# A change to a kernel

A Trainium2 kernel in raw Bass. Each change is traced through the code before it is run; then its result is given, and at the end why.

## The kernel

This version passes the check below. Parts that the changes do not touch are left out, as marked.

~~~python
import itertools
from contextlib import ExitStack
import numpy as np
import concourse.bass as bass
from concourse import mybir
F32 = mybir.dt.float32
F32R = mybir.dt.float32r
BF16 = mybir.dt.bfloat16
I32 = mybir.dt.int32
ALU = mybir.AluOpType
ACT = mybir.ActivationFunctionType
P = 128
B, T, D = 16, 512, 128
NB = T // P
H = 16
NG = 4
GH = H // NG
D0 = 64
D1 = D // H
HID = 384
NHID = HID // P
M1, IN1 = 64, 16
NE = M1 * IN1 // P
EPS = 1e-5
RING = 8
NEG = -1e30
DEQ = 1.0 / 127.0
RES = {}
_at = 0
for _name, _n in [("ident", P), ("wkv", P), ("vs", P), ("maskq", T), ("maskk", P), ("onehot", NG * 32), ("lowmask", 2),
                  ("bqk", 2 * NG), ("bqk_low", 2 * NG), ("wv", P), ("bv", P), ("wp", P), ("bp", P), ("win", P),
                  ("bin", 1), ("w1", NE), ("b1", NE), ("w2", NE * 32), ("b2", 1), ("wo1", P), ("bout", P)]:
    RES[_name] = (_at, _at + _n)
    _at += _n
NRES = _at
STG = {"wq": (0, 1024), "qk": (1024, 2048), "sel": (2048, 3072), "exp": (3072, 4096)}
NSTG = 4096
ST2 = {"nullsel": (0, 1024), "null": (1024, 1088)}
NST2 = 1088
KOFF = (0, 512, 896, 1152)
SPANS = [(slice(P * kb, P * kb + P), slice(P * kb, T), slice(*o)) for kb, o in enumerate(((0, 512), (0, 384), (0, 256), (256, 512)))]
def kw(kb):
    return T - P * kb
def steps(text):
    return [tuple(int(x) if x.isdigit() else x for x in word.split(".")) for word in text.split()]
FIRST = steps("""
    ln.0 nx.0 xt.0 kv prep0.0 gate.0 prep0.1 up.0 gate.1 vs up.1 prep0.2 sm.0.0.0 sm.0.0.1 sm.0.1.0 sm.0.0.2 sm.0.1.1
    prep0.3 sm.0.1.2 sm.0.2.0 sm.0.2.1 sm.0.3.0 sm.0.3.1 sm.0.2.2 sm.0.3.2 max.0.0 gate.2 up.2 sm.0.4.0 mt.0.0
    sm.0.5.0 sm.0.4.1 sm.0.6.0 sm.0.5.1 down sm.0.4.2 sm.0.6.1 sm.0.7.0 st.0.0.0 st.0.1.0 st.0.0.1 st.0.1.1 st.0.0.2
    st.0.1.2 st.0.2.0 prep0.4 sm.0.5.2 st.0.3.0 sm.0.7.1 st.0.2.1 st.0.3.1 sm.0.6.2 st.0.2.2 sm.0.7.2 max.0.1 st.0.3.2
    av0.0.0 mt.0.1 av0.0.1 av0.1.0 den.0 av0.1.1 prep0.5 sm.0.8.0 st.0.4.0 st.0.5.0 st.0.4.1 sm.0.9.0 st.0.5.1
    sm.0.8.1 st.0.4.2 st.0.5.2 prep0.6 sm.0.9.1 st.0.6.0 sm.0.8.2 st.0.7.0 st.0.6.1 sm.0.9.2 sm.0.10.0 sm.0.11.0
    st.0.7.1 sm.0.10.1 st.0.6.2 sm.0.10.2 sm.0.11.1 st.0.7.2 sm.0.11.2 max.0.2 prep0.7 sm.0.12.0 sm.0.13.0 av0.2.0
    mt.0.2 av0.2.1 av0.3.0 den.1 av0.3.1 sm.0.12.1 st.0.8.0 st.0.9.0 sm.0.14.0 sm.0.12.2 st.0.8.1 st.0.9.1 st.0.8.2
    st.0.9.2 sm.0.13.1 sm.0.14.1 st.0.10.0 sm.0.15.0 st.0.11.0 sm.0.13.2 sm.0.15.1 st.0.10.1 st.0.11.1 sm.0.14.2
    st.0.10.2 sm.0.15.2 st.0.11.2 av0.4.0 max.0.3 mt.0.3 av0.4.1 av0.5.0 den.2 av0.5.1 st.0.12.0 st.0.13.0 st.0.12.1
    st.0.13.1 st.0.12.2 st.0.13.2 st.0.14.0 st.0.15.0 av0.6.0 st.0.14.1 st.0.15.1 st.0.14.2 st.0.15.2 av0.6.1 av0.7.0
    den.3 av0.7.1 denc
""")
BOTH = steps("""
# ... lines 61 to 78 left out
LAST = steps("""
# ... lines 80 to 86 left out
SUMS = 7
LEADS = {"kv": 0, "prep0": 0, "s1": 1, "prep1": 1}
LATE = {stp for stp in LAST}
def flow_order():
    order = [(stp, 0) for stp in FIRST]
    for i in range(1, B):
        order += [(stp, i - (stp in LATE)) for stp in BOTH]
    return order + [(stp, B - 1) for stp in LAST]
class Flow:
# ... lines 96 to 100 left out
        for stp, i in order:
# ... lines 102 to 122 left out
    def _plan(self, i, name):
        return self.unit[name[0] if isinstance(name[0], tuple) else name, i]
    def bank(self, i, *name):
        return self.banks[self._plan(i, name)[0]]
    def filled(self, i, *name):
        return self.bank_filled[self._plan(i, name)[0]]
    def drained(self, i, *name):
        return self.bank_drained[self._plan(i, name)[0]]
    def at(self, i):
        return (lambda *name: self.bank(i, *name), lambda *name: self.filled(i, *name), lambda *name: self.drained(i, *name))
    def nth(self, i, *name):
        return self._plan(i, name)[1] + 1
    def after(self, i, *name):
        return self._plan(i, name)[1] + 2
    def distinct(self, i, own, *names):
        last = {}
        for name in names:
            b, k = self.unit[name, i]
            if b != self.unit[own, i][0] and k >= self.unit[last.get(b, name), i][1]:
                last[b] = name
        return last.values()
def two_layers(nc, x_d, res_d, stg_d, st2_d, wout_d, wg_d, wu_d, wd_d, out_d):
    with ExitStack() as ctx:
        def sb(name, shape, dt=F32):
            return ctx.enter_context(nc.sbuf_tensor(name, shape, dt))
        def sem(name):
            return ctx.enter_context(nc.semaphore(name))
# ... lines 150 to 155 left out
        wout = sb("wout", [P, H // 2, P])
        wdown = sb("wdown", [P, NHID, P])
        null_out = sb("null_out", [P, P])
        ident_b, maskk_b = sb("ident_b", [P, P], BF16), sb("maskk_b", [P, P], BF16)
        half_neg = sb("half_neg", [P, NB])
        x_t, xn = sb("x_t", [P, NB, D]), sb("xn", [P, NB, D])
        x1_t = sb("x1_t", [P, NB, D])
        stats, mv, var_e, rstd = sb("stats", [P, NB, 6]), sb("mv", [P, NB, 2]), sb("var_e", [P, NB]), sb("rstd", [P, NB])
        xf = sb("xf", [P, T])
        x_lead = sb("x0_lead", [P, T], F32R), sb("x1_lead", [P, T], F32R)
        x_rest = sb("x0_rest", [P, T], F32R), sb("x1_rest", [P, T], F32R)
        k_lead, k_rest = sb("k_lead", [P, T], F32R), sb("k_rest", [P, 2, T], F32R)
        v0, s_null = sb("v0", [P, NB, D0]), sb("s_null", [P, H, NB])
        q_rest, cut1 = sb("q_rest", [P, 2, T], F32R), sb("cut1", [P, T], F32R)
        q_two, q_max = sb("q_two", [P, RING, T], F32R), sb("q_max", [P, RING, T], F32R)
        q1_st, k1_st = sb("q1_st", [P, 2, T], F32R), sb("k1_st", [P, 2, T], F32R)
        o0, o1 = sb("o0", [P, H // 2, T]), sb("o1", [P, NG, T])
        probs = sb("probs0", [P, GH, 1280]), sb("probs1", [P, GH, 1280])
        v1 = sb("v1", [P, NB, H * (D1 + 1) + 32 - (D1 + 1)])
        rowmax = sb("rowmax0", [P, 2 * GH, NB]), sb("rowmax1", [P, 2 * GH, NB])
        max_parts = sb("max_parts0", [P, 2, 2 * GH * NB]), sb("max_parts1", [P, 2, 2 * GH * NB])
        max_t = sb("max_t0", [2 * GH * NB, 2, P], F32R), sb("max_t1", [2 * GH * NB, 2, P], F32R)
        p_arg, p_null = sb("p_arg", [P, H, NB]), sb("p_null", [P, H, NB])
        den_s = sb("den_s", [P, T])
        den_t, rec = sb("den_t", [P, H, NB]), sb("rec", [P, H, NB])
        rt_in = sb("rt_in", [P, NB, P])
        rt_r, rt_f = cut1, sb("rt_f", [P, T])[:]
        gated0, f1 = sb("gated0", [P, T]), sb("f1", [P, T])
        hg, hidden, pieces = f1, o1[:, 0:NHID], o1
        th = att_t = den_s
        s_parts, att = cut1[:], xn[:].rearrange("p n (h d) -> p n h d", h=H)
        g1 = xf
        rec1 = sb("rec1", [P, 2, H])
        banks = [ctx.enter_context(nc.psum_tensor(f"bank{n}", [P, T], F32)) for n in range(8)]
        stage = probs[0][:].rearrange("p h c -> p (h c)")
        stage2 = o0[:].rearrange("p h c -> p (h c)")
        stage_i = o1[:].rearrange("p h c -> p (h c)").bitcast(I32)
        def R(name):
            return res[:, RES[name][0]:RES[name][1]]
        ident = R("ident")
        counts = {}
        def counting(name, per, step=1, base=0):
            s = sem(name)
            counts[s.name] = per, step, base
            return s
        def count(i, s, n):
            per, step, base = counts[s.name]
            return (i * per + n + base) * step
        bank_filled = [sem(f"bank{n}_filled") for n in range(8)]
        bank_drained = [sem(f"bank{n}_drained") for n in range(8)]
        x_loaded, x_reloaded = counting("x_loaded", 1, 16), counting("x_reloaded", 1, 16)
        out_stored = counting("out_stored", 1, 16, 1)
        var_made = counting("var0_made", 1), counting("var1_made", 1)
        rstd_made = counting("rstd0_made", 1), counting("rstd1_made", 1)
        xn_made = counting("xn0_made", 1), counting("xn1_made", 1)
        x1_made, out_made = counting("x1_made", 1), counting("out_made", 1)
        lead_made = sem("lead0_made"), sem("lead1_made")
        parts_made = counting("parts0_made", NG), counting("parts1_made", NG)
        q_top = [counting(f"q_top{n}", 5 * H // 8, 16) for n in range(4)]
        q_rows = counting("q_rows", H, 16)
        q1_rows = counting("q1_rows", NG * GH, 16)
        p_arg_made, p_null_made = counting("p_arg_made", NG), counting("p_null_made", NG)
        probs_used = counting("probs_used", NG)
        rt_made = counting("rt_made", 1)
        th_made = counting("th0_made", NHID + 1), counting("th1_made", 1)
        dve_chain = sem("dve_chain0"), sem("dve_chain1")
        passed = sem("passed")
        loads, setup_v, setup_p, setup_g, setup_b = sem("loads"), sem("setup_v"), sem("setup_p"), sem("setup_g"), sem("setup_b")
        flow = Flow(flow_order(), banks, bank_filled, bank_drained)
        nth, after = flow.nth, flow.after
        block = ctx.enter_context(nc.Block())
        @block.sync
        def _(sp):
            sp.dma_start(res[:], res_d).then_inc(loads, 16)
            sp.dma_start(stage[:, 0:NSTG], stg_d).then_inc(loads, 16)
            sp.dma_start(stage2[:, 0:NST2], st2_d).then_inc(loads, 16)
            sp.dma_start(wout[:], wout_d.rearrange("(c p) n -> p c n", p=P)).then_inc(loads, 16)
            sp.dma_start(stage_i[:, 0:HID], wg_d).then_inc(loads, 16)
            sp.dma_start(stage_i[:, HID:2 * HID], wu_d).then_inc(loads, 16)
            sp.dma_start(stage_i[:, 2 * HID:3 * HID].rearrange("p (c n) -> p c n", c=NHID),
                         wd_d.rearrange("(c p) n -> p c n", p=P)).then_inc(loads, 16)
            xv = x_d.rearrange("b (n p) d -> b p n d", p=P)
            ov = out_d.rearrange("b (n p) d -> b p n d", p=P)
            sp.dma_start(x_t[:], xv[0]).then_inc(x_loaded, 16)
            for stp, i in flow.order:
                bank, filled, drained = flow.at(i)
                kind = stp[0]
                if kind == "xt" and stp[1] == 0:
                    sp.wait_ge(xn_made[0], count(i, xn_made[0], 1))
                    sp.sem_inc(passed, 1)
                    if i + 1 < B:
                        sp.dma_start(x_t[:], xv[i + 1]).then_inc(x_loaded, 16)
                elif kind == "lt":
                    sp.wait_ge(out_stored, count(i, out_stored, 0))
                    sp.sem_inc(passed, 1)
                    sp.dma_start(x1_t[:], xv[i]).then_inc(x_reloaded, 16)
                elif kind == "prep0":
                    p = stp[1]
                    r, made = 2 * p % RING, q_top[p % 4]
                    rest = q_rest[:, p % 2, :].bitcast(F32)
                    up, low = slice(0, D0), slice(D0, P)
                    sp.wait_ge(lead_made[0], flow.lead[stp, i])
                    sp.sem_inc(passed, 1)
                    sp.dma_start(q_two[up, r, :].bitcast(F32), q_max[up, r, :].bitcast(F32)).then_inc(made, 16)
                    sp.dma_start(q_two[low, r + 1, :].bitcast(F32), q_max[low, r, :].bitcast(F32)).then_inc(made, 16)
                    sp.wait_ge(drained(stp), after(i, stp))
                    sp.sem_inc(passed, 1)
                    sp.dma_start(q_two[low, r, :].bitcast(F32), rest[up]).then_inc(made, 16)
                    sp.dma_start(q_two[up, r + 1, :].bitcast(F32), rest[low]).then_inc(made, 16)
                    sp.dma_start(q_max[low, r + 1, :].bitcast(F32), q_max[low, r, :].bitcast(F32)).then_inc(made, 16)
                elif kind == "mt":
                    layer, g = stp[1:]
                    src = max_t[layer][:, g % 2, :].bitcast(F32)
                    sp.wait_ge(drained(stp), after(i, stp))
                    sp.sem_inc(passed, 1)
                    if layer == 0:
                        for j in range(GH):
                            r, top = (GH * g + j) % RING, (0 if j % 2 else D0)
                            sp.dma_start(q_max[top:top + 2, r, :].bitcast(F32), src[8 * j:8 * j + 8]).then_inc(q_rows, 16)
                    else:
                        for j in range(GH):
                            sp.dma_start(q1_st[32 * j + 24:32 * j + 26, g % 2, :].bitcast(F32),
                                         src[8 * j:8 * j + 8]).then_inc(q1_rows, 16)
                elif kind == "proj":
                    sp.wait_ge(out_made, count(i, out_made, 1))
                    sp.sem_inc(passed, 1)
                    sp.dma_start(ov[i], x1_t[:]).then_inc(out_stored, 16)
            sp.wait_ge(out_stored, 16 * (B + 1))
            sp.wait_ge(x_loaded, 16 * B)
        @block.gpsimd
        def _(pool):
            ones = v1[:, :, 0:H * (D1 + 1)].rearrange("p n (h c) -> p n h c", h=H)[:, :, :, D1]
            for b in range(8):
                pool.sem_inc(bank_drained[b], 1)
            pool.sem_inc(out_stored, 16)
            nc.gpsimd.memset(half_neg[:], -0.5).then_inc(setup_g, 1)
            nc.gpsimd.memset(q_max[:].bitcast(F32), 0.0).then_inc(setup_g, 1)
            nc.gpsimd.memset(k_rest[:].bitcast(F32), 0.0).then_inc(setup_g, 1)
            nc.gpsimd.memset(rt_in[:], 0.0).then_inc(setup_g, 1)
            nc.gpsimd.memset(v1[:], 0.0).then_inc(setup_g, 1)
            pool.wait_ge(setup_g, 5)
            nc.gpsimd.memset(k_rest[D0:D0 + 2, 0, :].bitcast(F32), -1.0).then_inc(setup_g, 1)
            pool.wait_ge(setup_g, 6)
            nc.gpsimd.memset(k_rest[0:2, 1, :].bitcast(F32), -1.0).then_inc(setup_g, 1)
            pool.wait_ge(setup_g, 7)
            nc.gpsimd.memset(ones, 1.0).then_inc(setup_g, 1)
            pool.wait_ge(setup_g, 8)
            def rstd_of(i, layer):
                pool.wait_ge(var_made[layer], count(i, var_made[layer], 1))
                nc.gpsimd.tensor_tensor(rstd[:], var_e[:], half_neg[:], ALU.pow).then_inc(rstd_made[layer], 1)
            for stp, i in flow.order:
                if stp[0] == "ln":
                    rstd_of(i, stp[1])
        @block.scalar
        def _(act):
            def copy(out, in_):
                return nc.scalar.activation(out, in_, ACT.Copy)
            act.wait_ge(loads, 16 * 7)
            act.wait_ge(setup_v, 1)
            act.wait_ge(setup_g, 8)
            for stp, i in flow.order:
                bank, filled, drained = flow.at(i)
                kind = stp[0]
                if kind == "xt":
                    act.wait_ge(filled(stp), nth(i, stp))
                    ps = bank(stp)
                    copy(xf[:], ps[:])
                    copy(x_lead[stp[1]][:], ps[:]).then_inc(lead_made[stp[1]], 1)
                elif kind == "kv":
                    act.wait_ge(filled(stp), nth(i, stp))
                    ps = bank(stp)
                    copy(k_lead[:], ps[:]).then_inc(lead_made[0], 1)
                elif kind == "prep0":
                    act.wait_ge(filled(stp), nth(i, stp))
                    ps = bank(stp)
                    copy(q_max[:, 2 * stp[1] % RING, :], ps[:]).then_inc(lead_made[0], 1)
                elif kind == "prep1":
                    g = stp[1]
                    for n, which in enumerate("qk"):
                        act.wait_ge(filled("prep1", which, g), nth(i, "prep1", which, g))
                        ps = bank("prep1", which, g)
# ... lines 337 to 343 left out
                elif kind == "mt":
# ... lines 345 to 348 left out
                    if layer == 0:
                        if g == 0 and i >= 1:
                            act.wait_ge(rt_made, count(i - 1, rt_made, 1))
                        act.wait_ge(p_arg_made, count(i, p_arg_made, g + 1))
                        nc.scalar.activation(p_null[:, GH * g:GH * g + GH, :], p_arg[:, GH * g:GH * g + GH, :],
                                                              ACT.Exp, scale=D0 ** -0.5).then_inc(p_null_made, 1)
                elif kind == "st" and stp[1] == 0:
                    h, u = stp[2:]
                    if u == 0 and (i >= 1 or h >= GH):
                        act.wait_ge(probs_used, count(i, probs_used, h // GH))
                    a, b = ((0, 512), (512, 896), (896, 1280))[u]
                    act.wait_ge(filled(stp), nth(i, stp))
# ... lines 361 to 385 left out
                elif kind == "av0" and stp[2] == 1:
                    p = stp[1]
                    act.wait_ge(filled("av0", p), nth(i, "av0", p))
                    copy(o0[:, p, :], bank("av0", p)[:]).then_inc(drained("av0", p), 1)
                elif kind == "denc":
                    if i >= 1:
                        act.wait_ge(out_made, count(i - 1, out_made, 1))
                    act.wait_ge(filled("den"), nth(i, "den"))
                    ps = bank("den")
# ... lines 395 to 429 left out
        def _(dve):
# ... lines 431 to 433 left out
            def setup(ins):
                nonlocal n
                n += 1
                ins.then_inc(setup_b, 1)
                dve.wait_ge(setup_b, n)
            def stg(name):
                return stage[:, STG[name][0]:STG[name][1]]
            def cut_weights(lead, rest, full):
                setup(v.tensor_copy(lead, full))
                setup(v.tensor_tensor(rest, full, lead.bitcast(F32), ALU.subtract))
# ... lines 444 to 448 left out
            setup(v.tensor_copy(maskk_b[:], R("maskk")))
# ... lines 450 to 452 left out
                setup(v.tensor_reduce(R("vs")[:, D0 + h:D0 + h + 1], gated0[:, 0:D0], mybir.AxisListType.X, ALU.add))
# ... lines 454 to 460 left out
            setup(v.tensor_copy(null_out[:], banks[0][:, 0:P]))
            v.tensor_copy(gated0[:, 0:1], ident[:, 0:1]).then_inc(setup_v, 1)
            chained = itertools.count(1), itertools.count(1)
            for stp, i in flow.order:
                bank, filled, drained = flow.at(i)
                kind = stp[0]
                if kind == "ln":
                    if stp[1] == 0:
                        dve.wait_ge(x_loaded, count(i, x_loaded, 1))
                    layer = stp[1]
                    for n in range(NB):
# ... lines 472 to 478 left out
                    dve.wait_ge(dve_chain[layer], next(chained[layer]))
                    v.tensor_scalar(var_e[:], mv[:, :, 1], EPS, None, ALU.add).then_inc(var_made[layer], 1)
                elif kind == "nx":
                    layer = stp[1]
                    dve.wait_ge(rstd_made[layer], count(i, rstd_made[layer], 1))
                    if layer == 1 and i + 1 < B:
                        dve.wait_ge(flow.filled(i + 1, "xt", 0), nth(i + 1, "xt", 0))
# ... lines 486 to 505 left out
                elif kind == "prep0":
                    p = stp[1]
                    dve.wait_ge(lead_made[0], flow.lead[stp, i])
                    if p >= 2:
                        dve.wait_ge(q_top[p % 4 - 2], count(i, q_top[p % 4 - 2], 5 * ((p - 2) // 4 + 1)))
                    v.tensor_tensor(q_rest[:, p % 2, :], bank(stp)[:], q_max[:, 2 * p % RING, :].bitcast(F32),
                                    ALU.subtract).then_inc(drained(stp), 1)
                elif kind == "prep1":
# ... lines 514 to 516 left out
                    for n, (which, dst) in enumerate((("q", q1_st[:, g % 2, :]), ("k", k1_st[:, g % 2, :]))):
                        dve.wait_ge(lead_made[1], flow.lead[stp, i] - 1 + n)
                        v.scalar_tensor_tensor(dst, bank("prep1", which, g)[:], R("bqk")[:, NG * n + g:NG * n + g + 1],
                                               cut1[:].bitcast(F32), ALU.add, ALU.subtract).then_inc(drained("prep1", which, g), 1)
                elif kind == "sm":
                    layer, n, u = stp[1:]
# ... lines 523 to 528 left out
                            last = v.tensor_tensor_reduce(ps[:, at:at + w], ps[:, at:at + w], R("maskq")[:, T - w:T], 1.0, -3e38,
                                                          ALU.add, ALU.max, rowmax[layer][:, h % (2 * GH), qb:qb + 1])
# ... lines 531 to 547 left out
                elif kind == "gate":
                    dve.wait_ge(th_made[0], count(i, th_made[0], stp[1] + 1))
                    if stp[1] >= 1:
                        dve.wait_ge(drained("up", stp[1] - 1), after(i, "up", stp[1] - 1))
                    ps = bank(stp)
                    v.scalar_tensor_tensor(hg[:], th[:], 1.0, ps[:], ALU.add, ALU.mult).then_inc(drained(stp), 1)
                elif kind == "up":
                    dve.wait_ge(filled(stp), nth(i, stp))
# ... lines 556 to 558 left out
                elif kind == "down":
                    dve.wait_ge(th_made[0], count(i, th_made[0], NHID + 1))
                    ps = bank(stp)
                    v.scalar_tensor_tensor(gated0[:], th[:], 1.0, ps[:], ALU.add, ALU.mult).then_inc(drained(stp), 1)
                elif kind == "lt":
                    dve.wait_ge(filled(stp), nth(i, stp))
                    ps = bank(stp)
                    d = ps[:].rearrange("p (n j c) -> p n j c", n=NB, j=GH)
                    for g in range(NG):
                        if g == NG - 1:
                            dve.wait_ge(p_null_made, count(i, p_null_made, NG))
                        last = v.tensor_copy(den_t[:, GH * g:GH * g + GH, :].rearrange("p h n -> p n h"), d[:, :, :, g])
                    last.then_inc(drained(stp), 1)
                    dve.wait_ge(drained(stp), after(i, stp))
                    v.tensor_tensor(den_t[:], den_t[:], p_null[:], ALU.add).then_inc(dve_chain[1], 1)
                    dve.wait_ge(dve_chain[1], next(chained[1]))
                    v.reciprocal(rec[:], den_t[:]).then_inc(dve_chain[1], 1)
# ... lines 576 to 586 left out
                elif kind == "out0" and stp[1] == H // 2 - 1:
# ... lines 588 to 590 left out
                    dve.wait_ge(drained("out0"), after(i, "out0"))
                    dve.wait_ge(x_reloaded, count(i, x_reloaded, 1))
                    v.tensor_tensor(x1_t[:].rearrange("p n d -> p (n d)"), x1_t[:].rearrange("p n d -> p (n d)"), gated0[:],
                                    ALU.add).then_inc(x1_made, 1)
                    dve.wait_ge(x1_made, count(i, x1_made, 1))
                elif kind == "v1":
                    dve.wait_ge(filled(stp), nth(i, stp))
# ... lines 598 to 603 left out
                elif kind == "s1":
                    dve.wait_ge(lead_made[1], flow.lead[stp, i])
                    ps = bank(stp)
                    v.scalar_tensor_tensor(s_parts[M1:P, :], ps[M1:P, :], R("bin")[M1:P], s_parts[M1:P, :].bitcast(F32),
                                                 ALU.add, ALU.subtract).then_inc(drained(stp), 1)
                elif kind == "con" and stp[1] == 1:
                    dve.wait_ge(filled(stp), nth(i, stp))
                    dve.wait_ge(drained("con", 0), after(i, "con", 0))
                    v.tensor_tensor(g1[:], bank(stp)[:], g1[:], ALU.add).then_inc(drained(stp), 1)
                elif kind == "ffo":
                    dve.wait_ge(filled(stp), nth(i, stp))
                    for n in range(NB):
                        last = v.tensor_tensor(f1[:, P * n:P * n + P], bank(stp)[:, P * n:P * n + P], R("bout"), ALU.add)
                    last.then_inc(drained(stp), 1)
                    dve.wait_ge(th_made[1], count(i, th_made[1], 1))
                    v.scalar_tensor_tensor(f1[:], th[:], 1.0, f1[:], ALU.add, ALU.mult).then_inc(dve_chain[1], 1)
                    dve.wait_ge(dve_chain[1], next(chained[1]))
                elif kind == "tr":
# ... lines 622 to 632 left out
                elif kind == "proj":
# ... lines 634 to 640 left out
                    v.tensor_tensor(x1_t[:].rearrange("p n d -> p (n d)"), x1_t[:].rearrange("p n d -> p (n d)"),
                                    f1[:], ALU.add).then_inc(out_made, 1)
        @block.tensor
        def _(pe):
# ... lines 645 to 651 left out
            def three(ps, w_lead, w_rest, x_l, x_r):
                mm(ps, w_lead, x_l, start=True, stop=False)
                mm(ps, w_rest, x_l, start=False, stop=False)
                return mm(ps, w_lead, x_r, start=False, stop=True)
            def masked(ps, u):
                if u < 2:
                    mm(ps[:, 0:P], maskk_b[:], ident_b[:], start=True, stop=False, skip_group_check=True)
                else:
                    both_diag = ps[:].rearrange("p (n c) -> p n c", n=2)[:, :, 0:P]
                    mm(both_diag, maskk_b[:], ident_b[:].unsqueeze(1).broadcast_to([P, 2, P]), start=True, stop=False,
                       skip_group_check=True)
            def queries(q, qs):
                return q[:, qs] if qs.stop - qs.start > P else q[:, qs].unsqueeze(1).broadcast_to([q.shape[0], 2, P])
            for stp, i in flow.order:
                bank, filled, drained = flow.at(i)
                kind = stp[0]
                if kind == "xt":
                    pe.wait_ge(xn_made[stp[1]], count(i, xn_made[stp[1]], 1))
                    pe.wait_ge(drained(stp), nth(i, stp))
                    ps = bank(stp)
# ... lines 672 to 674 left out
                elif kind == "kv":
# ... lines 676 to 678 left out
                    ps = bank(stp)
                    mm(ps[:], R("wkv"), xf[:], start=True, stop=True).then_inc(filled(stp), 1)
                elif kind == "vs":
                    pe.wait_ge(drained(stp), nth(i, stp))
# ... lines 683 to 700 left out
                elif kind == "sm" and stp[1] == 0:
# ... lines 702 to 705 left out
                    if h % 2 == 0 and u == 0:
                        p = h // 2
                        pe.wait_ge(q_top[p % 4], count(i, q_top[p % 4], 5 * (p // 4 + 1)))
                    pe.wait_ge(drained(stp), nth(i, stp))
                    ps = bank(stp)
                    for qb in ((3,), (0, 2), (1,))[u]:
                        w, at = P * max(qb + 1, 2), (P if qb == 2 else 0)
                        last = mm(ps[:, at:at + w], q_two[:, h % RING, P * qb:P * qb + P], k_lead[:, 0:w], start=True, stop=True)
                    last.then_inc(filled(stp), 1)
                elif kind == "sm":
                    g, u = stp[2:]
                    for name in flow.distinct(i, stp + (0,), ("prep1", "k", g)):
                        pe.wait_ge(drained(name), after(i, name))
                    for m, qb in enumerate(((3,), (0, 2), (1,))[u]):
                        w, at = P * max(qb + 1, 2), (P if qb == 2 else 0)
                        for j in range(GH):
                            name = stp + (j,)
                            if m == 0:
                                pe.wait_ge(drained(name), nth(i, name))
                            rows = slice(32 * j, 32 * j + 32)
                            last = mm(bank(name)[:, at:at + w], q1_st[rows, g % 2, P * qb:P * qb + P], k1_st[rows, g % 2, 0:w],
                                      start=True, stop=True)
                            if qb in (3, 2, 1):
                                last.then_inc(filled(name), 1)
                elif kind == "mt":
                    layer, g = stp[1:]
                    pe.wait_ge(parts_made[layer], count(i, parts_made[layer], g + 1))
                    pe.wait_ge(drained(stp), nth(i, stp))
                    ps = bank(stp)
                    nc.tensor.transpose(ps[0:2 * GH * NB, 0:P], max_parts[layer][:, g % 2, :], ident).then_inc(filled(stp), 1)
                elif kind == "st" and stp[1] == 0:
                    h, u = stp[2:]
                    if h % GH == 0 and u == 0:
                        pe.wait_ge(q_rows, count(i, q_rows, GH * (h // GH + 1)))
                    pe.wait_ge(drained(stp), nth(i, stp))
                    ps = bank(stp)
                    masked(ps, u)
                    for kb in ((0,), (1,), (2, 3))[u]:
                        ks, qs, o = SPANS[kb]
                        mm(ps[:, o], k_lead[:, ks], queries(q_two[:, h % RING], qs), start=False, stop=False, skip_group_check=True)
                        last = mm(ps[:, o], k_rest[:, h % 2, ks], queries(q_max[:, h % RING], qs), start=False, stop=True,
                                  skip_group_check=True)
                    last.then_inc(filled(stp), 1)
                elif kind == "st":
                    g, u = stp[2:]
                    if u == 0:
                        pe.wait_ge(q1_rows, count(i, q1_rows, GH * (g + 1)))
                    for j in range(GH):
                        name = stp + (j,)
                        pe.wait_ge(drained(name), nth(i, name))
                        masked(bank(name), u)
                    for kb in ((0,), (1,), (2, 3))[u]:
                        ks, qs, o = SPANS[kb]
                        for j in range(GH):
                            rows = slice(32 * j, 32 * j + 32)
                            last = mm(bank(stp + (j,))[:, o], k1_st[rows, g % 2, ks], queries(q1_st[rows, g % 2], qs),
                                      start=False, stop=True, skip_group_check=True)
                            if kb != 2:
                                last.then_inc(filled(stp + (j,)), 1)
                elif kind == "gate" or kind == "up":
                    n = 0 if kind == "gate" else 1
                    pe.wait_ge(drained(stp), nth(i, stp))
                    three(bank(stp)[:], wgu_lead[:, n, stp[1]], wgu_rest[:, n, stp[1]], x_lead[0][:],
                          x_rest[0][:]).then_inc(filled(stp), 1)
                elif kind == "down":
                    for name in flow.distinct(i, stp, ("up", NHID - 1)):
                        pe.wait_ge(drained(name), after(i, name))
                    pe.wait_ge(drained(stp), nth(i, stp))
                    ps = bank(stp)
                    for n in range(NB):
                        for c in range(NHID):
                            last = mm(ps[:, P * n:P * n + P], hidden[:, c, P * n:P * n + P], wdown[:, c], start=c == 0,
                                      stop=c == NHID - 1)
                    last.then_inc(filled(stp), 1)
                elif kind == "av0":
                    p, part = stp[1:]
                    if part == 0:
                        early = [("vs",)] if p == 0 else []
                        for name in flow.distinct(i, ("av0", p), ("st", 0, 2 * p + 1, 2), *early):
                            pe.wait_ge(drained(name), after(i, name))
                        pe.wait_ge(drained("av0", p), nth(i, "av0", p))
                    ps = bank("av0", p)
                    for kb in ((0, 3), (1, 2))[part]:
                        for c in range(2):
                            pr = probs[0][:, (2 * p + c) % GH, KOFF[kb]:KOFF[kb] + kw(kb)]
                            last = mm(ps[D0 * c:D0 * c + D0, P * kb:T], v0[:, kb, :], pr, start=kb == 0, stop=kb == 2,
                                      skip_group_check=True)
                    if part == 1:
                        last.then_inc(filled("av0", p), 1)
                elif kind == "den":
                    g = stp[1]
                    if g == 0:
                        pe.wait_ge(drained("den"), nth(i, "den"))
                    ps = bank("den")
                    for kb in range(NB):
                        for j in range(GH):
                            pr = probs[0][:, j, KOFF[kb]:KOFF[kb] + kw(kb)]
                            last = mm(ps[32 * j:32 * j + 32, P * kb:T], R("onehot")[:, 32 * g:32 * g + 32], pr,
                                      start=kb == 0 and g == 0, stop=kb == NB - 1 and g == NG - 1, skip_group_check=True)
                    last.then_inc(probs_used, 1)
                    if g == NG - 1:
                        pe.wait_ge(probs_used, count(i, probs_used, NG))
                        pe.sem_inc(filled("den"), 1)
                elif kind == "lt":
                    pe.wait_ge(drained("den"), after(i, "den"))
                    pe.wait_ge(drained(stp), nth(i, stp))
                    ps = bank(stp)
                    for n in range(NB):
                        last = nc.tensor.transpose(ps[:, P * n:P * n + P], den_s[:, P * n:P * n + P], ident)
                    last.then_inc(filled(stp), 1)
                elif kind == "rt":
                    pe.wait_ge(rt_made, count(i, rt_made, 1))
                    pe.wait_ge(drained(stp), nth(i, stp))
                    ps = bank(stp)
                    for n in range(NB):
                        last = nc.tensor.transpose(ps[:, P * n:P * n + P], rt_in[:, n, :], ident)
                    last.then_inc(filled(stp), 1)
                elif kind == "norm":
                    if stp[1] == 0:
                        for name in flow.distinct(i, stp, ("rt",)):
                            pe.wait_ge(drained(name), after(i, name))
                    pe.wait_ge(drained(stp), nth(i, stp))
                    mm(bank(stp)[:], sel[:, stp[1]], rt_r[:], start=True, stop=True).then_inc(filled(stp), 1)
                elif kind == "out0":
                    p = stp[1]
# ... lines 831 to 847 left out
                elif kind == "s1":
                    pe.wait_ge(drained(stp), nth(i, stp))
                    mm(bank(stp)[:], R("win"), xf[:], start=True, stop=True).then_inc(filled(stp), 1)
                elif kind == "ex":
                    if stp[1] == 0:
                        for name in flow.distinct(i, stp, ("s1",)):
                            pe.wait_ge(drained(name), after(i, name))
                    pe.wait_ge(drained(stp), nth(i, stp))
                    mm(bank(stp)[:], spread[:, stp[1]], s_parts, start=True, stop=True).then_inc(filled(stp), 1)
                elif kind == "con":
                    half = stp[1]
# ... lines 859 to 900 left out
                elif kind == "att":
                    for name in flow.distinct(i, stp, ("tr", NB - 2), ("tr", NB - 1)):
                        pe.wait_ge(drained(name), after(i, name))
                    pe.wait_ge(drained(stp), nth(i, stp))
                    ps = bank(stp)
                    for n in range(NB):
                        last = nc.tensor.transpose(ps[:, P * n:P * n + P], att[:, n].rearrange("p h d -> p (h d)"), ident)
                    last.then_inc(filled(stp), 1)
                elif kind == "proj":
                    for name in flow.distinct(i, stp, ("att",)):
                        pe.wait_ge(drained(name), after(i, name))
                    pe.wait_ge(drained(stp), nth(i, stp))
                    ps = bank(stp)
                    for n in range(NB):
                        last = mm(ps[:, P * n:P * n + P], att_t[:, P * n:P * n + P], R("wp"), start=True, stop=True)
                    last.then_inc(filled(stp), 1)
def kernel(L0_attn_x, L0_attn_Wq, L0_attn_Wkv, L0_attn_null_kv, L0_attn_Wout, L0_ffn_w_gate, L0_ffn_w_up, L0_ffn_w_down,
           L1_attn_W_qkv, L1_attn_b_qkv, L1_attn_W_proj, L1_attn_b_proj, L1_ffn_Win, L1_ffn_bin_, L1_ffn_W1, L1_ffn_b1,
           L1_ffn_W2, L1_ffn_b2, L1_ffn_Wout, L1_ffn_bout):
    import concourse.bacc as bacc
    from concourse.bass_utils import run_bass_kernel_spmd
    f = np.float32
    a = lambda v: np.asarray(v)
    rows = lambda v: np.broadcast_to(a(v).reshape(1, -1), (P, a(v).size))
    part = np.arange(P)
    ident = np.eye(P, dtype=f)
    maskq = np.zeros((P, T), f)
    maskq[:, T - P:] = np.where(part[None, :] > part[:, None], f(NEG), f(0))
    maskk = np.where(part[None, :] > part[:, None], f(NEG), f(0)).astype(f)
    onehot = np.zeros((P, NG, 32), f)
    for g in range(NG):
        onehot[:, g, g::4] = 1
    lowmask = np.zeros((P, 2), f)
    lowmask[part % 32 // D1 == 1, 0] = 1
    lowmask[part % 32 // D1 == 2, 1] = 1
    sel = np.zeros((P, H // 2, P), f)
    for h in range(H):
        sel[[h, H + h], h // 2, D0 * (h % 2):D0 * (h % 2) + D0] = 1
    spread = np.zeros((P, NE, P), f)
    for m in range(M1):
        c = IN1 * (m % (P // IN1))
        spread[[m, M1 + m], m // (P // IN1), c:c + IN1] = 1
    wkv = a(L0_attn_Wkv)
    vs = np.zeros((P, P), f)
    vs[:, 0:D0] = wkv
    nullsel = np.zeros((P, H // 2, P), f)
    for h in range(H):
        nullsel[D0 * (h % 2):D0 * (h % 2) + D0, h // 2, 2 * H + h] = a(L0_attn_null_kv)
    w3 = a(L1_attn_W_qkv).reshape(D, 3, NG, GH, D1)
    b3 = a(L1_attn_b_qkv).reshape(3, NG, GH, D1)
    qk = np.zeros((D, 2, NG, GH, 32), f)
    bqk = np.zeros((GH, 32, 2, NG), f)
    bqk_low = np.zeros((GH, 32, 2, NG), f)
    for n in range(2):
        for r in range(3):
            qk[:, n, :, :, D1 * r:D1 * r + D1] = w3[:, n]
            bqk[:, D1 * r:D1 * r + D1, n] = b3[n].transpose(1, 2, 0)
        bqk_low[:, D1 * (n + 1):D1 * (n + 2), n] = b3[n].transpose(1, 2, 0)
    bqk[:, 3 * D1:3 * D1 + 2, 1] = -1
    w2 = np.zeros((P, NE, 32), f)
    wo1 = np.zeros((P, D), f)
    b2 = np.zeros((P, 1), f)
    mt = P // IN1
    for m in range(M1):
        e, ml = m // mt, m % mt
        w2[IN1 * ml:IN1 * ml + IN1, e, mt * (e // 4) + ml] = a(L1_ffn_W2)[m]
        row = 32 * (e % 4) + mt * (e // 4) + ml
        wo1[row] = a(L1_ffn_Wout)[m]
        b2[row] = a(L1_ffn_b2)[m]
    two = lambda v: np.concatenate([v, v], axis=1)
    col = lambda v: a(v).reshape(NE, P).T
    packed = {
        "ident": ident, "wkv": two(wkv), "vs": vs, "maskq": maskq, "maskk": maskk, "onehot": onehot.reshape(P, -1),
        "lowmask": lowmask, "bqk": bqk.reshape(P, -1), "bqk_low": bqk_low.reshape(P, -1),
        "wv": a(L1_attn_W_qkv)[:, 2 * D:], "bv": rows(a(L1_attn_b_qkv)[2 * D:]), "wp": a(L1_attn_W_proj), "bp": rows(L1_attn_b_proj),
        "win": two(a(L1_ffn_Win)), "bin": two(a(L1_ffn_bin_).reshape(1, -1)).T, "w1": col(L1_ffn_W1), "b1": col(L1_ffn_b1),
        "w2": w2.reshape(P, -1), "b2": b2, "wo1": wo1, "bout": rows(L1_ffn_bout),
    }
    arrays = {
        "x": a(L0_attn_x),
        "res": np.ascontiguousarray(np.concatenate([packed[n] for n in RES], axis=1)),
        "stg": np.ascontiguousarray(np.concatenate([a(L0_attn_Wq), qk.reshape(D, -1), sel.reshape(P, -1), spread.reshape(P, -1)], axis=1)),
        "st2": np.ascontiguousarray(np.concatenate([nullsel.reshape(P, -1), rows(L0_attn_null_kv)], axis=1)),
        "wout": a(L0_attn_Wout),
        "wg": np.ascontiguousarray(a(L0_ffn_w_gate).T),
        "wu": np.ascontiguousarray(a(L0_ffn_w_up).T),
        "wd": np.ascontiguousarray(a(L0_ffn_w_down).T),
    }
    nc = bacc.Bacc("TRN2", target_bir_lowering=False, num_devices=1)
    aps = [nc.dram_tensor(f"{n}_dram", v.shape, mybir.dt.from_np(v.dtype), kind="ExternalInput").ap() for n, v in arrays.items()]
    out = nc.dram_tensor("out", (B, T, D), F32, kind="ExternalOutput").ap()
    two_layers(nc, *aps, out)
    r = run_bass_kernel_spmd(nc, [{f"{n}_dram": v for n, v in arrays.items()}], core_ids=[0])
    return r.results[0]["out"]
~~~

## The check

Each version is built for the chip and then run in the instruction-level simulator with its race detector on. The run must end, and the outputs must be finite and agree with the reference within bounds. A version can fail by a data race, a semaphore race, a deadlock, NaN or inf, wrong values, a read of memory that it has not written, or a refusal by the build. The simulator fills memory that was never written with NaN and refuses most reads of bytes that still belong to an earlier tile. The race detector takes semaphore waits and drains, with what follows from them, as order. Queue order serves between TensorE's matmuls and transposes, except in the row-tile case below; on another engine it does not order a compute instruction's write after an earlier compute instruction's read, whatever the distance. It also counts as data races, when nothing orders them, two engines on one PSUM bank and 32-partition quadrant, reads included; two matmuls from different row tiles of one tiling mode into one bank and quadrant; and two Pool instructions in which different Q7 cores both read or both write the same 16 partitions, the cores being counted from each operand's start partition. A wait on an engine's compute instruction covers its earlier compute instructions. Most reads of SBUF or PSUM bytes last written under another tensor's name are refused, padding included.

## Change 1, to the kernel above

~~~diff
--- before.py
+++ after.py
@@ -27,7 +27,7 @@
 DEQ = 1.0 / 127.0
 RES = {}
 _at = 0
-for _name, _n in [("ident", P), ("wkv", P), ("vs", P), ("maskq", T), ("maskk", P), ("onehot", NG * 32), ("lowmask", 2),
+for _name, _n in [("ident", P), ("wkv", P), ("vs", P), ("maskq", T), ("maskk", P), ("keep", P), ("onehot", NG * 32), ("lowmask", 2),
                   ("bqk", 2 * NG), ("bqk_low", 2 * NG), ("wv", P), ("bv", P), ("wp", P), ("bp", P), ("win", P),
                   ("bin", 1), ("w1", NE), ("b1", NE), ("w2", NE * 32), ("b2", 1), ("wo1", P), ("bout", P)]:
     RES[_name] = (_at, _at + _n)
@@ -216,6 +216,7 @@
         q1_rows = counting("q1_rows", NG * GH, 16)
         p_arg_made, p_null_made = counting("p_arg_made", NG), counting("p_null_made", NG)
         probs_used = counting("probs_used", NG)
+        selected = counting("selected", H)
         rt_made = counting("rt_made", 1)
         th_made = counting("th0_made", NHID + 1), counting("th1_made", 1)
         dve_chain = sem("dve_chain0"), sem("dve_chain1")
@@ -303,9 +304,22 @@
             def rstd_of(i, layer):
                 pool.wait_ge(var_made[layer], count(i, var_made[layer], 1))
                 nc.gpsimd.tensor_tensor(rstd[:], var_e[:], half_neg[:], ALU.pow).then_inc(rstd_made[layer], 1)
+            def diagonals(pr, u):
+                first = pr[:, :, 0:1024].rearrange("p h (n c) -> p h n c", n=2)[:, :, :, 0:P]
+                second = pr[:, :, 768:1280].rearrange("p h (n c) -> p h n c", n=2)[:, :, :, P:2 * P]
+                return first if u == 1 else second
+            def causal(pr):
+                kept = R("keep").unsqueeze(1).unsqueeze(1).broadcast_to([P, 2, 2, P])
+                return nc.gpsimd.tensor_tensor(pr, pr, kept, ALU.min)
             for stp, i in flow.order:
-                if stp[0] == "ln":
+                bank, filled, drained = flow.at(i)
+                kind = stp[0]
+                if kind == "ln":
                     rstd_of(i, stp[1])
+                elif kind == "st" and stp[1] == 0 and stp[2] % 2 == 1 and stp[3] >= 1:
+                    h, u = stp[2:]
+                    pool.wait_ge(drained(stp), after(i, stp))
+                    causal(diagonals(probs[0][:, (h - 1) % GH:h % GH + 1, :], u)).then_inc(selected, 1)
         @block.scalar
         def _(act):
             def copy(out, in_):
@@ -739,12 +753,10 @@
                         pe.wait_ge(q_rows, count(i, q_rows, GH * (h // GH + 1)))
                     pe.wait_ge(drained(stp), nth(i, stp))
                     ps = bank(stp)
-                    masked(ps, u)
                     for kb in ((0,), (1,), (2, 3))[u]:
                         ks, qs, o = SPANS[kb]
-                        mm(ps[:, o], k_lead[:, ks], queries(q_two[:, h % RING], qs), start=False, stop=False, skip_group_check=True)
-                        last = mm(ps[:, o], k_rest[:, h % 2, ks], queries(q_max[:, h % RING], qs), start=False, stop=True,
-                                  skip_group_check=True)
+                        mm(ps[:, o], k_lead[:, ks], queries(q_two[:, h % RING], qs), start=True, stop=False)
+                        last = mm(ps[:, o], k_rest[:, h % 2, ks], queries(q_max[:, h % RING], qs), start=False, stop=True)
                     last.then_inc(filled(stp), 1)
                 elif kind == "st":
                     g, u = stp[2:]
@@ -781,7 +793,8 @@
                     p, part = stp[1:]
                     if part == 0:
                         early = [("vs",)] if p == 0 else []
-                        for name in flow.distinct(i, ("av0", p), ("st", 0, 2 * p + 1, 2), *early):
+                        pe.wait_ge(selected, count(i, selected, 2 * p + 2))
+                        for name in flow.distinct(i, ("av0", p), *early):
                             pe.wait_ge(drained(name), after(i, name))
                         pe.wait_ge(drained("av0", p), nth(i, "av0", p))
                     ps = bank("av0", p)
@@ -927,6 +940,7 @@
     maskq = np.zeros((P, T), f)
     maskq[:, T - P:] = np.where(part[None, :] > part[:, None], f(NEG), f(0))
     maskk = np.where(part[None, :] > part[:, None], f(NEG), f(0)).astype(f)
+    keep = np.where(part[None, :] >= part[:, None], f(3e38), f(0)).astype(f)
     onehot = np.zeros((P, NG, 32), f)
     for g in range(NG):
         onehot[:, g, g::4] = 1
@@ -970,7 +984,7 @@
     two = lambda v: np.concatenate([v, v], axis=1)
     col = lambda v: a(v).reshape(NE, P).T
     packed = {
-        "ident": ident, "wkv": two(wkv), "vs": vs, "maskq": maskq, "maskk": maskk, "onehot": onehot.reshape(P, -1),
+        "ident": ident, "wkv": two(wkv), "vs": vs, "maskq": maskq, "maskk": maskk, "keep": keep, "onehot": onehot.reshape(P, -1),
         "lowmask": lowmask, "bqk": bqk.reshape(P, -1), "bqk_low": bqk_low.reshape(P, -1),
         "wv": a(L1_attn_W_qkv)[:, 2 * D:], "bv": rows(a(L1_attn_b_qkv)[2 * D:]), "wp": a(L1_attn_W_proj), "bp": rows(L1_attn_b_proj),
         "win": two(a(L1_ffn_Win)), "bin": two(a(L1_ffn_bin_).reshape(1, -1)).T, "w1": col(L1_ffn_W1), "b1": col(L1_ffn_b1),
~~~

### Trace

1. The diff, in order.
- `RES` gains `("keep", P)`: 128 columns of `res`, and later names move.
- New semaphore `selected`, `counting("selected", H)`: 16 per batch item, step 1.
- Pool gains `diagonals`, `causal` and a branch on odd-head layer-0 `st` steps with u = 1 or 2. It touches `probs[0]`, `R("keep")`, `drained(stp)` and `selected`.
- PE layer-0 `st` loses `masked(ps, u)`. The first matmul becomes `start=True`, and `skip_group_check` goes.
- PE `av0` part 0 gains a wait on `selected` and loses the name `("st", 0, 2 * p + 1, 2)`.
- The host builds `keep` and packs it.

2. Packing. `res` is built from `[packed[n] for n in RES]`, so host order follows `RES`. `keep` is [128, 128], matching its width P, and `R(name)` recomputes every offset. Before, `RES` holds 2340 columns; after, 2468. Growth is 512 bytes per partition. The printed tensors come to roughly 170 KB with the new `res`, but lines 150 to 155 are left out, so the total cannot be formed. The growth is small.

3. Which columns does Pool clip? `KOFF` = 0, 512, 896, 1152. `first` takes 0:1024 as 2 x 512 and keeps 0:128 of each: columns 0:128 and 512:640, the kb 0 and kb 1 diagonals. `second` takes 768:1280 as 2 x 256 and keeps 128:256 of each: 896:1024 and 1152:1280, the kb 2 and kb 3 diagonals. All four match.

4. Is the mask the right way round? `masked` computed `maskk_b.T @ ident`. `maskk[p, c]` is NEG for c > p, so the product is NEG where key k > query q. `keep` is 3e38 where column q >= partition k, else 0. The minimum of a non-negative exponential and 0 is 0; elsewhere the value survives. Same causal set, diagonal included.

5. Can an unmasked score break the exponential? The subtracted maximum covers causal keys only, so a forbidden score may give a value above 1. Overflow needs a scaled gap near 88, whereas `scale=D0 ** -0.5` on projections of normalised rows suggests gaps of a few units. By arithmetic alone even inf would be clipped to 0 by the minimum, where a multiply would make NaN. Input sizes are not printed, so a small doubt remains.

6. Operand legality. The output and first input are [128, 2, 2, 128] with free steps 1280, 512 (or 256) and 1; `kept` has steps 0, 0, 1. That is three free dimensions on a partition dimension of one row step, which fits the 4-D operand layout the Trainium skill gives on its SBUF page. All operands are F32 in SBUF, and Pool touches no PSUM. The queue already runs `tensor_tensor` with `ALU.pow`; the Trainium skill does not list `min` for Pool, but it is an ordinary elementwise operation.

7. Who writes `keep` before Pool reads it? The first SP DMA, on `loads`. Pool never waits on `loads` itself. Its wait is on `drained(stp)`, raised by ACT, and ACT began with `act.wait_ge(loads, 16 * 7)`. The order follows through ACT.

8. Are the exponentials ready? For h = 1, u = 1 Pool touches slots 0:2, columns 0:128 and 512:640, written by `st.0.0.0`, `st.0.1.0`, `st.0.0.1` and `st.0.1.1`. `FIRST` lists them in that order, and the wait is for `st.0.1.1`, covering ACT's earlier work. For u = 2 the last writer is `st.0.1.2`. Middle, h = 9: 8.0, 9.0, 8.1, 9.1, 8.2, 9.2. Last, h = 15: 14.0, 15.0, 14.1, 15.1, 14.2, 15.2. Slots `(15-1)%4 : 15%4+1` are 2:4. While Pool runs u = 1, ACT writes 896:1280, disjoint. The ACT drain lines (361 to 385) and `BOTH` are left out; the old PE wait on the same drain shows that it stood for the written probabilities.

9. Can the Pool wait on a bank semaphore be met by the wrong increment? `after` is use index + 2, with the initial increment from Pool counted. The next increment of that bank needs a PE refill that itself waits for this drain. So the threshold has one possible increment.

10. Counts on `selected`. Each odd head gives two increments: 8 x 2 = 16 = H. p = 0, i = 0 waits 2, after h = 1; p = 3 waits 8, after h = 7; p = 7 waits 16. At i = 15, p = 7 waits 256 = 16 x 16. Only Pool increments it, in flow order.

11. Does `den` read clipped data? In `FIRST`, `den.0` follows `av0.1.0`, which waited for 4, so all four slots are done. `den.3` follows `av0.7.0`, which waited for 16. The unprinted `BOTH` likely has the same placement, since `den` has no wait of its own for the exponentials.

12. Does ACT overwrite a slot while Pool still edits it? ACT for h = 4 waits `probs_used` 1, raised by `den.0`, which follows PE's wait on `selected` 4. Pool is therefore finished. `av0.1.1` reads after `den.0`, yet PE fills `st.0.4.0` after it and ACT waits on that fill. The Pool write is in the same chain.

13. What went with the removed waits? PE used to wait for ACT's `st(2p+1, 2)` drain. `selected` 2p+2 is raised by the Pool instruction that waited on exactly that drain, so everything earlier on ACT is still covered. `("vs",)` stays for p = 0; `distinct` drops it only when it shares the `av0` bank, where the own drain wait covers it.

14. PSUM flags without the mask matmul. u = 0: columns 0:512, start then accumulate. u = 1: 0:384. u = 2: kb 2 opens and closes on 0:256, then kb 3 starts on 256:512. The second start clears the bits of the whole bank but not its data, per the Trainium skill's PSUM page, and the kb 2 group is already closed. `down` holds the same sequence-of-groups shape without the skip flag.

15. Pool neighbours. Successive `causal` calls touch different columns or slots, except across groups, which step 12 orders. Every operand starts at partition 0, so each Q7 core keeps its own 16 partitions. `rstd_of` touches other tensors.

16. Deadlock? Pool now blocks on `st` between `ln` steps. Each wait points to work earlier in the one flow order: `st` fill and drain, or `var_made` by DVE. PE's `av0` waits on an earlier Pool item, so no printed line closes a cycle.

17. Weighing. No fault was found. The riskiest access is Pool's in-place edit of `probs[0]`, closed on one side by `pool.wait_ge(drained(stp), after(i, stp))` and on the other by `pe.wait_ge(selected, count(i, selected, 2 * p + 2))`. The remaining doubt lies in the left-out `BOTH` order, the SBUF total and the size of unmasked scores. The forecast is a pass.

Verdict before the run: it passes the check (chance of passing: 86 in 100).

### Result

The version was refused by the build.

~~~text
AssertionError: tensor_tensor on nc.gpsimd: min with in0 dt.float32, in1 dt.float32 and out dt.float32 has no Pool-engine datapath: with a floating-point out the Pool engine runs only pow, or add, subtract and mult on floating-point inputs (neuron-cc: NCC_IBIR766 "the Pool engine only supports pow/add/subtract/mult for float TensorTensor", or NCC_IXCG966 / NCC_IXCG083 when in0 is a 32- or 64-bit integer); use nc.vector.tensor_tensor
  line 1006, in kernel: two_layers(nc, *aps, out)
  line 286, in two_layers: @block.gpsimd
  line 322, in _: causal(diagonals(probs[0][:, (h - 1) % GH:h % GH + 1, :], u)).then_inc(selected, 1)
  line 313, in causal: return nc.gpsimd.tensor_tensor(pr, pr, kept, ALU.min)
~~~

## Trying a fix

The build stops at `causal`: `min` on float32 inputs and output has no Pool datapath in `tensor_tensor`, which knows only `pow`, `add`, `subtract` and `mult` there. Step 6 took `min` for an ordinary elementwise operation. The new line `return nc.gpsimd.tensor_tensor(pr, pr, kept, ALU.min)` sets it off; the `pow` in `rstd_of` is allowed, and no other printed Pool instruction has the slip. This repair zeroes the forbidden half of four diagonals after ACT wrote them and before PE reads them. A Pool `mult` by 1 or 0 would also build. Here the clip, with its wait and its `selected` increment, moves to the Vector queue, as the message proposes. The mask matmuls stay removed.

~~~diff
--- before.py
+++ after.py
@@ -305,20 +305,7 @@
                 pool.wait_ge(var_made[layer], count(i, var_made[layer], 1))
                 nc.gpsimd.tensor_tensor(rstd[:], var_e[:], half_neg[:], ALU.pow).then_inc(rstd_made[layer], 1)
-            def diagonals(pr, u):
-                first = pr[:, :, 0:1024].rearrange("p h (n c) -> p h n c", n=2)[:, :, :, 0:P]
-                second = pr[:, :, 768:1280].rearrange("p h (n c) -> p h n c", n=2)[:, :, :, P:2 * P]
-                return first if u == 1 else second
-            def causal(pr):
-                kept = R("keep").unsqueeze(1).unsqueeze(1).broadcast_to([P, 2, 2, P])
-                return nc.gpsimd.tensor_tensor(pr, pr, kept, ALU.min)
             for stp, i in flow.order:
-                bank, filled, drained = flow.at(i)
-                kind = stp[0]
-                if kind == "ln":
+                if stp[0] == "ln":
                     rstd_of(i, stp[1])
-                elif kind == "st" and stp[1] == 0 and stp[2] % 2 == 1 and stp[3] >= 1:
-                    h, u = stp[2:]
-                    pool.wait_ge(drained(stp), after(i, stp))
-                    causal(diagonals(probs[0][:, (h - 1) % GH:h % GH + 1, :], u)).then_inc(selected, 1)
         @block.scalar
         def _(act):
@@ -451,4 +438,11 @@
                 ins.then_inc(setup_b, 1)
                 dve.wait_ge(setup_b, n)
+            def diagonals(pr, u):
+                first = pr[:, :, 0:1024].rearrange("p h (n c) -> p h n c", n=2)[:, :, :, 0:P]
+                second = pr[:, :, 768:1280].rearrange("p h (n c) -> p h n c", n=2)[:, :, :, P:2 * P]
+                return first if u == 1 else second
+            def causal(pr):
+                kept = R("keep").unsqueeze(1).unsqueeze(1).broadcast_to([P, 2, 2, P])
+                return nc.vector.tensor_tensor(pr, pr, kept, ALU.min)
             def stg(name):
                 return stage[:, STG[name][0]:STG[name][1]]
@@ -493,4 +487,8 @@
                     dve.wait_ge(dve_chain[layer], next(chained[layer]))
                     v.tensor_scalar(var_e[:], mv[:, :, 1], EPS, None, ALU.add).then_inc(var_made[layer], 1)
+                elif kind == "st" and stp[1] == 0 and stp[2] % 2 == 1 and stp[3] >= 1:
+                    h, u = stp[2:]
+                    dve.wait_ge(drained(stp), after(i, stp))
+                    causal(diagonals(probs[0][:, (h - 1) % GH:h % GH + 1, :], u)).then_inc(selected, 1)
                 elif kind == "nx":
                     layer = stp[1]
~~~

No Pool `min` remains, and the clip keeps its wait on ACT's drain, its columns and its 16 increments of `selected` per item, so PE's thresholds hold. The new risk is a deadlock: DVE now waits for ACT's layer-0 `st` drains too, and a forward wait in the left-out order or lines could close a cycle. The printed waits point to earlier steps. The SBUF total, unchanged by the move, also stays unproved; a pass is likely. Chance of passing: 80 in 100.

The patched version passed the check.

The run confirms that the Vector clip builds and meets every part of the check; the patched version was not run on a chip. The patch cures the fault. It gives up the Pool placement: the clip now waits in order in the Vector queue. "The printed waits point to earlier steps" was partly a guess: DVE's `nx` wait on `flow.filled(i + 1, "xt", 0)` rests on the left-out `BOTH`. The Pool `mult` was not tried.

## Why change 1 failed

The rule comes from the message: which operations a Pool `tensor_tensor` may run depends on the dtypes of its inputs and its output together, and the build tests this while it builds the `@block.gpsimd` body, so no shape, wait or value takes part. Before the change these lines were protected because the layer-0 mask was added in PSUM by `masked(ps, u)`, and the `pow` in `rstd_of` was the one Pool `tensor_tensor`.

On a chip. The build refuses this version, so no program exists and nothing reaches a chip.

The trace in hindsight. Step 6 saw the open point and closed it without ground: it passed `min` as ordinary, and let the neighbouring `ALU.pow` vouch for another operation. The code gave the engine, the operation and F32 for `probs0`; the declaration of `res` is left out, but its host data is float32 and the message confirms the dtype.

Step 17 carried the unchecked point forward: its closing doubts named `BOTH`, the SBUF total and score size, and not the operation. The recounts of steps 2, 3 and 10 hold: 2340 and 2468 columns, the diagonal columns 0:128, 512:640, 896:1024 and 1152:1280, and 16 increments of `selected` per item. The patched version keeps those columns and increments and passed, so of the first version's parts only the engine had to change for this check.

To carry over. When a change puts a `tensor_tensor` on Pool, check the ALU operation with the dtypes of both inputs and the output: by the message, a floating-point out allows only pow, or add, subtract and mult on floating-point inputs. A different operation already running on that queue is no evidence.
